# A change to a kernel

A Trainium2 kernel in raw Bass. Each change is traced through the code before it is run; then its result is given, and at the end why.

## The inputs

From the reference program:

~~~python
kernel_name = 'mk_early_fusion_d2_tok_img256_r4_ecc6dc'
~~~

The reference program's inputs, by name, type and shape:

~~~text
x: float32 [8, 1, 1024, 64]
txt: float32 [8, 32, 64]
L0_tok_d_gamma_batched: float32 [1024, 1024]
L0_tok_Wq: float32 [64, 64]
L0_tok_bq: float32 [64]
L0_tok_Wk: float32 [64, 64]
L0_tok_bk: float32 [64]
L0_tok_Wv: float32 [64, 64]
L0_tok_bv: float32 [64]
L0_tok_Wo: float32 [64, 64]
L0_tok_bo: float32 [64]
L0_tok_prelu_a: float32 []
L0_attn_qkv_w: float32 [64, 192]
L0_attn_qkv_b: float32 [192]
L0_attn_proj_w: float32 [64, 64]
L0_attn_proj_b: float32 [64]
L0_attn_rpb_table: float32 [127, 8]
L0_ffn_gate_w: float32 [64, 16]
L0_ffn_gate_b: float32 [16]
L0_ffn_w1: float32 [16, 64, 128]
L0_ffn_b1: float32 [16, 128]
L0_ffn_w2: float32 [16, 128, 64]
L0_ffn_b2: float32 [16, 64]
L0_ffn_gamma: float32 [64]
L0_ffn_beta: float32 [64]
L1_attn_Wq: float32 [64, 64]
L1_attn_Wkv: float32 [128, 64]
L1_attn_Wproj: float32 [64, 64]
L1_attn_bproj: float32 [64]
L1_ffn_ln1_w: float32 [64]
L1_ffn_ln2_w: float32 [64]
L1_ffn_wq: float32 [64, 64]
L1_ffn_wk: float32 [32, 64]
L1_ffn_wv: float32 [32, 64]
L1_ffn_wo: float32 [64, 64]
L1_ffn_router_w: float32 [8, 64]
L1_ffn_w1: float32 [8, 170, 64]
L1_ffn_w2: float32 [8, 64, 170]
L1_ffn_w3: float32 [8, 170, 64]
~~~

## The kernel

This version passes the check below. Parts that the changes do not touch are left out, as marked.

~~~python
from contextlib import ExitStack
import numpy as np
import concourse.bass as bass
from concourse import mybir
F32 = mybir.dt.float32
BF16 = mybir.dt.bfloat16
U32 = mybir.dt.uint32
ALU = mybir.AluOpType
ACT = mybir.ActivationFunctionType
AX = mybir.AxisListType
P = 128
B = 8
TX = 1024
TT = 32
N = TX + TT
C = 64
NT = 9
FULL = 8
NPAD = NT * P
BANK = 512
TH = N // 3
LN_EPS = 1e-5
RMS_EPS = 1e-6
ENGINES = ("sp", "pool", "pe", "act", "dve")
class Names:
    def __init__(self, nc, ctx, const, stage):
        self.nc, self.ctx, self.const, self.stage = nc, ctx, const, stage
        self.side = ("left", "right")[const["building"] % 2]
    def sb(self, name, shape, dt=F32):
        return self.ctx.enter_context(self.nc.sbuf_tensor(f"{self.stage}_{name}", shape, dt, side=self.side))
    def sems(self, *names):
        held, made = self.const["held"][self.const["building"]]
        new = [held.enter_context(self.nc.semaphore(f"{self.stage}_{n}")) for n in names]
        made.extend(new)
        return new
    def pool_dma(self, const, n):
        return [const["ctx"].enter_context(self.nc.semaphore(f"{self.stage}_pool_dma{i}")) for i in range(n)]
# ... lines 38 to 88 left out
def apart(eng, const):
    eng.sem_inc(const["passed"], 1)
def build_constants(nc, const):
    with ExitStack() as ctx:
        zeroed, made = (const["ctx"].enter_context(nc.semaphore(n)) for n in ("cst_zeroed", "cst_made"))
# ... lines 94 to 103 left out
def at_least(eng, sem, value):
    if not isinstance(value, int) or value > 0:
        eng.wait_ge(sem, value)
def by_two(eng, step):
    step(0, 0, True, False)
    for it in range(0, (B - 2) // 2):
        for u in range(2):
            step(it * 2 + (1 + u), (1 + u) % 2, False, False)
    step(B - 1, (B - 1) % 2, False, True)
# ... lines 113 to 118 left out
def arrived(eng, sems, b, par, n=1):
    eng.wait_ge(sems[par], (b // 2 + 1) * 16 * n if isinstance(b, int) else (b - par) * 8 * n + 16 * n)
def token_mix(nc, a, const, ps, h_out):
# ... lines 122 to 125 left out
    ACC, SIDE = (2, 3), (5, 6, 7)
    QK_BANK, V_BANK = (7, 5, 6, 7), 5
    with ExitStack() as ctx:
        nm = Names(nc, ctx, const, "mix")
# ... lines 130 to 166 left out
        S = dict(zip(names, nm.sems(*names)))
# ... lines 168 to 225 left out
                pool.tensor_tensor(xs[:, :, 2, :], xrest[:, :, :], xs[:, :, 1, :], ALU.subtract).then_inc(S["low_made"], 1)
# ... lines 227 to 255 left out
            def values(b, par):
                pe.wait_ge(S["qrest_made"], b * 4 + 2)
                for t in range(nt):
                    for n, (w, xx) in enumerate(((wA, x1), (wB, x1), (wC, x2))):
                        mm = pe.matmul(ps[:, V_BANK, t * C:(t + 1) * C], xx[:, t * P:(t + 1) * P], w[:, V0:V0 + C],
                                       start=n == 0, stop=n == 2)
                mm.then_inc(S["v_mm"], 1)
# ... lines 263 to 291 left out
            def step(b, par, first, last):
                for n in range(NS):
                    scores(b, par, n + 2, last)
                    if n % 2:
                        weigh(b, par, n // 2)
                    beside(b, par, first, last, n, end_parts, front_parts)
# ... lines 298 to 354 left out
            def step(b, par, first, last):
                if not first:
                    end(b - 1, 1 - par)
                    end_rows(b - 1, 1 - par)
                if not last:
                    front(b + 1, 1 - par)
# ... lines 361 to 397 left out
            def values(b, par):
                dve.wait_ge(S["v_mm"], b + 1)
                dve.tensor_tensor(v[:, par, :, :], ps[:, V_BANK, :].rearrange("p (t c) -> p t c", c=C),
                                  bv[:, :].unsqueeze(1).broadcast_to([P, nt, C]), ALU.add).then_inc(S["v_made"], 1)
# ... lines 402 to 410 left out
            def step(b, par, first, last):
                for n in range(NS):
                    dve.wait_ge(S["s_mm"], b * NS + n + 1)
                    at_least(dve, S["pv_mm"], b * nt + n // 2 - 1)
                    dve.tensor_tensor(g[:, n % 4, :], ps[:, n % 2, :], gamT[:, n // 2, (n % 2) * BANK:(n % 2 + 1) * BANK],
                                      ALU.mult).then_inc(S["g_made"], 1)
                    beside(b, par, first, last, n, end_parts, front_parts)
# ... lines 418 to 438 left out
    var_made, root_made, rstd_made = sems
# ... lines 440 to 442 left out
def heads_prep(nc, a, const, ps, h_in, qt_d, kt_d, qs_d, v_d, vt_d):
    H, D = 8, 8
    R = 64
    with ExitStack() as ctx:
        nm = Names(nc, ctx, const, "pre")
        h = nm.sb("h", [P, 2, NT, C])
        bst = nm.sb("bst", [P, NT, 6])
        stats = nm.sb("stats", [P, NT, 2])
        var = nm.sb("var", [P, NT])
        sq = nm.sb("sq", [P, NT])
        rstd = nm.sb("rstd", [P, NT])
        xn = nm.sb("xn", [P, NT, C])
        xT = nm.sb("xT", [C + 1, NPAD])
        w = nm.sb("w", [C + 1, 3 * C])
        qs = nm.sb("qs", [P, NT, H * R], BF16)
        ks = nm.sb("ks", [P, NT, H * R], BF16)
        rest = nm.sb("rest", [P, 5, 2, 2 * C])
        qT = nm.sb("qT", [P, 4, N], BF16)
        kT = nm.sb("kT", [P, 4, N], BF16)
        v = nm.sb("v", [P, 2, NT, H, 32])
        vt = nm.sb("vt", [64, H, 32])
# ... lines 464 to 473 left out
        v_out = nm.sems("v_out0", "v_out1")
# ... lines 475 to 479 left out
        def parts(x, m, slot0, n, step=1):
# ... lines 481 to 600 left out
            def root(b):
                act.wait_ge(var_made, b + 1)
                act.activation(sq[:, :], var[:, :], ACT.Sqrt).then_inc(root_made, 1)
# ... lines 604 to 649 left out
        def _(dve):
# ... lines 651 to 694 left out
            def step(b, par, first, last):
                if not last:
                    norm(b + 1, 1 - par)
                for m in range(NB):
# ... lines 699 to 702 left out
                    for s, (x, has) in enumerate(((qs, 0), (ks, 1))):
                        at_least(dve, low_made, (b - 1) * 2 * NB + 2 * m + s + 1)
                        got = ps[:, 3 + m, 0:n * 3 * C].rearrange("p (t c) -> p t c", c=3 * C)[:, :, s * C:(s + 1) * C]
# ... lines 706 to 746 left out
def attend(nc, a, const, ps, stage, causal, qt_d, kt_d, v_d, vt_d, o_d, corner=None):
# ... lines 748 to 752 left out
    D = 16 if causal else 8
    DV = D + 1
    groups, maxes = third_groups(causal), max_chunks(causal)
    NG, NC, NM = len(groups), sum(len(g) for _, g in groups), len(maxes)
    RING, MRING = 8, 3
    first_chunk = [0]
    for _, g in groups:
# ... lines 760 to 762 left out
    with ExitStack() as ctx:
        nm = Names(nc, ctx, const, stage)
        QW = 2 if causal else 1
        qT = nm.sb("qT", [P, U, 2, N], BF16)
        kT = nm.sb("kT", [P, U, N], BF16)
        ms = nm.sb("ms", [P, NT, QW * P], BF16)
        v = nm.sb("v", [P, U, NT, 2, 32])
        vt = nm.sb("vt", [64, U, 2, 32])
# ... lines 771 to 815 left out
        def _(sp):
# ... lines 817 to 820 left out
            def load(it, u):
                bi, pp = pair_of(it, u)
# ... lines 823 to 825 left out
                heads = [(qT[:, u, :, :], q_in.rearrange("b w p n -> p (b w) n"))] if causal else \
# ... lines 827 to 841 left out
        def _(pool):
# ... lines 843 to 854 left out
            def step(it):
                for u in range(U):
                    pool.wait_ge(o_cp, (it * U + u + 1) * 3)
                    for g in range(4):
                        s, par = g // 2, g % 2
                        bi, pp = pair_of(it, u)
                        r = (2 * pp + s) * DV
                        dst = o_d[bi, par, r:r + DV, :].rearrange("b p n -> (b p) n")
                        pool.dma_start(dst, o[32 * g:32 * g + DV, u % 2, :]).then_inc(stored[u % 2], 16)
# ... lines 864 to 866 left out
        def _(pe):
            enter(pe, const, "pe")
            pe.wait_ge(mask_set if causal else cor_hi, 2 if causal else 3)
            eye = const["eye16"]
            def ring_free(pos, k, last):
                kind, ahead, n = side[pos - MRING]
# ... lines 873 to 906 left out
            def side_step(it, u, pos, last):
                kind, ahead, n = side[pos]
# ... lines 909 to 956 left out
            def values(it, u, g):
# ... lines 958 to 975 left out
            def step(it, last):
                for u in range(U):
                    for g in range(NG):
                        if u == 0 and g == 0:
                            pe.wait_ge(t_cp, (it * U + 1) * QT)
                            scores(it, 0, 0, last)
                        if g + 1 < NG:
                            scores(it, u, g + 1, last)
                        elif u + 1 < U:
                            pe.wait_ge(t_cp, (it * U + u + 2) * QT)
                            scores(it, u + 1, 0, last)
                        values(it, u, g)
# ... lines 988 to 1083 left out
            def step(it, last):
                for u in range(U - 1 if last else U):
                    make(it * U + u + 1, (u + 1) % U)
# ... lines 1087 to 1092 left out
def attend_heads(nc, a, const, ps, qt_d, kt_d, qs_d, v_d, vt_d, o_d, corner):
# ... lines 1094 to 1097 left out
    D = 8
    DV = D + 1
    QT, MRING, PRING = 2, 3, 4
# ... lines 1101 to 1115 left out
    with ExitStack() as ctx:
        nm = Names(nc, ctx, const, stage)
        qT = nm.sb("qT", [P, U, N], BF16)
        qm = nm.sb("qm", [P, 2, N], BF16)
        qs = nm.sb("qs", [P, U, NT, P], BF16)
        kT = nm.sb("kT", [P, U, N], BF16)
# ... lines 1122 to 1124 left out
        vt = nm.sb("vt", [64, U, 2, 32])
# ... lines 1126 to 1154 left out
        def _(sp):
            enter(sp, const, "sp")
            first_loads(sp, const)
            def load(it, u):
                if u == 0:
                    arrived_heads(sp, it)
                bi = bass.ds(it, 1)
# ... lines 1162 to 1179 left out
        def _(pool):
# ... lines 1181 to 1184 left out
            def step(it):
                for u in range(U):
                    pool.wait_ge(o_cp, (it * U + u + 1) * 3)
                    for g in range(4):
                        s, par = g // 2, g % 2
                        r = (2 * u + s) * DV
                        dst = o_d[bass.ds(it, 1), par, r:r + DV, :].rearrange("b p n -> (b p) n")
                        pool.dma_start(dst, o[32 * g:32 * g + DV, u % 2, :]).then_inc(stored[u % 2], 16)
# ... lines 1193 to 1195 left out
        def _(pe):
            enter(pe, const, "pe")
            pe.wait_ge(cor_hi, 3)
            eye = const["eye16"]
            def ring_free(pos, k, last):
                kind, ahead, n = side[pos - MRING]
# ... lines 1202 to 1209 left out
            def max_scores(m, u):
                kind, s, j, c = maxes[m]
# ... lines 1212 to 1237 left out
            def side_step(it, u, pos, last):
                kind, ahead, n = side[pos]
# ... lines 1240 to 1282 left out
            def values(it, u, g):
# ... lines 1284 to 1301 left out
            def step(it, last):
                for u in range(U):
                    for g in range(NG):
                        if u == 0 and g == 0:
                            pe.wait_ge(t_cp, (it * U + 1) * QT)
                            scores(it, 0, 0, last)
                        if g + 1 < NG:
                            scores(it, u, g + 1, last)
                        elif u + 1 < U:
                            pe.wait_ge(t_cp, (it * U + u + 2) * QT)
                            scores(it, u + 1, 0, last)
                        values(it, u, g)
# ... lines 1314 to 1405 left out
            def step(it, last):
                for u in range(U - 1 if last else U):
                    make(it * U + u + 1, (u + 1) % U)
# ... lines 1409 to 1414 left out
def project(nc, a, const, ps, stage, heads, D, o_d, w_in_d, bias_d, res_d, h_out, least=None):
    NO = o_d.shape[1]
    DV = D + 1
    HR = heads * DV
    with ExitStack() as ctx:
        nm = Names(nc, ctx, const, stage)
# ... lines 1421 to 1441 left out
        S = dict(zip(names, nm.sems(*names)))
# ... lines 1443 to 1458 left out
        def _(sp):
# ... lines 1460 to 1466 left out
            def load_rows(b, par):
                bi = bass.ds(b, 1)
# ... lines 1469 to 1471 left out
            def store(b):
                bi = bass.ds(b, 1)
# ... lines 1474 to 1505 left out
                pool.tensor_tensor(xs[:, par, :, 2, :], arest[:, :, :], xs[:, par, :, 1, :], ALU.subtract).then_inc(S["low_made"], 1)
# ... lines 1507 to 1513 left out
            def step(b, par, first, last):
                rest(b, par)
                if not first:
                    back(b - 1, 1 - par)
                low(b, par)
# ... lines 1519 to 1556 left out
            def step(b, par, first, last):
                if not first:
                    stacks(b - 1, 1 - par)
                if not last:
                    front(b + 1, 1 - par)
                if not first:
                    back(b - 1, 1 - par)
# ... lines 1564 to 1587 left out
            def step(b, par, first, last):
                hi(b, par)
                if not first:
                    back(b - 1, 1 - par)
                mid(b, par)
# ... lines 1593 to 1601 left out
        def _(dve):
# ... lines 1603 to 1610 left out
            def front(b, par):
                dve.wait_ge(S["ot_mm"], b + 1)
                for i, (t0, t1) in enumerate(SPAN):
                    n = rows(t0)
                    got = ps[0:n, t0 // 7, (t0 % 7) * HR:(t0 % 7 + t1 - t0) * HR].rearrange("p (a d) -> p a d", d=DV)
# ... lines 1616 to 1622 left out
                for i, (t0, t1) in enumerate(SPAN):
                    n = rows(t0)
                    got = ps[0:n, t0 // 7, (t0 % 7) * HR:(t0 % 7 + t1 - t0) * HR].rearrange("p (a d) -> p a d", d=DV)
# ... lines 1626 to 1642 left out
            def step(b, par, first, last):
                if not last:
                    add_parts(b + 1, 1 - par)
                    front(b + 1, 1 - par)
                if not first:
                    back(b - 1, 1 - par)
# ... lines 1649 to 1660 left out
MT = 6
# ... lines 1662 to 1664 left out
def moe(nc, a, const, ps, stage, relu, E, h_in, outer, h_out, gate_w, gate_b, norm_w, w1_d, b1_d, w3_d, w2_d, b2_d,
# ... lines 1666 to 1682 left out
    with ExitStack() as ctx:
        nm = Names(nc, ctx, const, stage)
# ... lines 1685 to 1698 left out
        stats = nm.sb("stats", [P, MT, 2])
        var = nm.sb("var", [P, MT])
        sq = nm.sb("sq", [P, MT])
        rstd = nm.sb("rstd", [P, MT])
        cen = nm.sb("cen", [P, MT, C])
        xn = nm.sb("xn", [P, 2, MT, C])
# ... lines 1705 to 1741 left out
        S = dict(zip(names, nm.sems(*names)))
        h_sem = nm.sems("h_in0", "h_in1")
        block = const["block"]
        WB, SIDE, ACC = 4, 6, 7
# ... lines 1746 to 1814 left out
            def step(k, par, first, last):
                if not last and not (isinstance(k, int) and k == MK - 2):
                    sp.wait_ge(S["xn_made"], k + 1)
                    load(k + 2, par)
                if k == MK - 1:
                    ahead(sp, const)
                end_rows(k)
                if not first:
                    store(k - 1)
# ... lines 1824 to 1855 left out
            def step(k, par, first, last):
                for n in range(NH):
                    beside(k, par, first, last, n, end_parts, ())
# ... lines 1859 to 1945 left out
            def step(k, par, first, last):
                for n in range(NH):
                    two, one = over(k, par, n + 2, last), over(k, par, n + 1, last)
                    if two:
                        up1(two)
                    if one:
                        spread(one)
                        if not relu:
                            up3(one)
                    down(k, par, n)
                    beside(k, par, first, last, n, end_parts, route_parts)
# ... lines 1957 to 1972 left out
        def _(act):
            enter(act, const, "act")
            def root(j, par):
                act.wait_ge(S["var_made"], j + 1)
                act.activation(sq[:, :], var[:, :], ACT.Sqrt).then_inc(S["root_made"], 1)
# ... lines 1978 to 1995 left out
            def step(k, par, first, last):
                for n in range(NH):
                    m, r = hr(n), (par * NH + n) % RING
                    act.wait_ge(S["z_mm"], k * NH + n + 1)
                    at_least(act, S["g_made" if relu else "sw_made"], k * NH + n - RING + 1)
                    if relu:
                        zb = 2 * r
                        act.activation(act1[0:m, r, :, :], ps[0:m, zb:zb + 2, 0:EN], ACT.Relu, bias=b1[0:m, n:n + 1])\
                            .then_inc(S["act_made"], 1)
                    else:
                        act.activation(act1[0:m, r, :, :], ps[0:m, 0:2, 0:EN], ACT.Silu).then_inc(S["act_made"], 1)
                    beside(k, par, first, last, n, end_parts, route_parts)
# ... lines 2008 to 2014 left out
        def _(dve):
            enter(dve, const, "dve")
            def made(j, name):
                dve.wait_ge(S[name], j + 1)
# ... lines 2019 to 2048 left out
                    dve.tensor_tensor(xn[:, par, :, :], cen[:, :, :], scale, ALU.mult).then_inc(S["xn_made"], 1)
# ... lines 2050 to 2054 left out
            def top_(j, par):
                made(j, "lg_mm")
                got = ps[:, SIDE, 0:MT * E].rearrange("p (t e) -> p t e", e=E)
# ... lines 2058 to 2118 left out
            def add(j, par):
# ... lines 2120 to 2139 left out
                dve.tensor_scalar(var2[:, :], stats2[:, :, 1], LN_EPS, None, ALU.add).then_inc(S["var2_made"], 1)
# ... lines 2141 to 2196 left out
def linear_attn(nc, a, const, ps, h_in, o_d):
    H, D = 8, 8
    DV = D + 1
    with ExitStack() as ctx:
        nm = Names(nc, ctx, const, "lin")
        h = nm.sb("h", [P, 2, NT, C])
        bst = nm.sb("bst", [P, NT, 6])
        stats = nm.sb("stats", [P, NT, 2])
        var = nm.sb("var", [P, NT])
        sq = nm.sb("sq", [P, NT])
        rstd = nm.sb("rstd", [P, NT])
        xn = nm.sb("xn", [P, NT, C])
        xT = nm.sb("xT", [C, N])
# ... lines 2210 to 2224 left out
        S = dict(zip(names, nm.sems(*names)))
# ... lines 2226 to 2237 left out
        def _(sp):
# ... lines 2239 to 2241 left out
            def load(b, par):
                arrived_rows(sp, b)
                bi = bass.ds(b, 1)
                sp.dma_start(h[:, par, 0:FULL, :], h_b[bi, 0:TX, :].rearrange("b (t p) c -> p (b t) c", p=P)).then_inc(h_sem[par], 16)
                sp.dma_start(h[0:TT, par, FULL, :], h_b[bi, TX:N, :].rearrange("b n c -> (b n) c")).then_inc(h_sem[par], 16)
            def step(b, par, ahead):
                if ahead:
                    sp.wait_ge(S["xn_made"], (b + 1) * NT)
                    load(b + 2, par)
# ... lines 2251 to 2263 left out
        def _(pe):
# ... lines 2265 to 2275 left out
            def step(b, par, first, last):
# ... lines 2277 to 2286 left out
                for j in range(3):
                    pe.matmul(ps[0:C, j, 0:TH], wq[:, :], xT[:, j * TH:(j + 1) * TH], start=True, stop=True)\
# ... lines 2289 to 2303 left out
            by_two(pe, step)
        @block.scalar
        def _(act):
            enter(act, const, "act")
            def root(b):
                act.wait_ge(S["var_made"], b + 1)
                act.activation(sq[:, :], var[:, :], ACT.Sqrt).then_inc(S["root_made"], 1)
            def copy_turned(b):
                at_least(act, S["q_mm"], b * 3)
                for c in range(3):
                    n = min(4 * P, N - 4 * c * P)
                    act.wait_ge(S["xt_mm"], b * 3 + c + 1)
                    act.activation(xT[:, 4 * c * P:4 * c * P + n], ps[0:C, 3 + c, 0:n], ACT.Identity)\
                        .then_inc(S["xt_cp"], 1)
            def step(b, par, first, last):
                if not last:
                    root(b + 1)
                at_least(act, S["cx_mm"], b)
                for c, (t0, t1) in enumerate(TILES):
                    n = rows(t0)
                    act.wait_ge(S["kneg_made"], b * 3 + c + 1)
                    act.activation(va[0:n, t0:t1, 0:C],
                                   ps[0:n, 3 + c, 0:(t1 - t0) * P].rearrange("p (t c) -> p t c", c=P)[:, :, C:P],
                                   ACT.Identity).then_inc(S["va_made"], 1)
                    act.activation(kexp[0:n, t0:t1, :], kneg[0:n, t0:t1, :], ACT.Exp).then_inc(S["kexp_made"], 1)
# ... lines 2329 to 2337 left out
            root(0)
            copy_turned(0)
            by_two(act, step)
        @block.vector
        def _(dve):
            enter(dve, const, "dve")
            def made(k, name):
                dve.wait_ge(S[name], k + 1)
            def measure(b, par):
                arrived(dve, h_sem, b, par, 2)
                for t in range(NT):
                    st = dve.bn_stats(bst[:, t, :], h[:, par, t, :])
                st.then_inc(S["st_made"], 1)
                made(b, "st_made")
                apart(dve, const)
                for t in range(NT):
                    st = dve.bn_aggr(stats[:, t, :], bst[:, t, :])
                st.then_inc(S["agg_made"], 1)
                made(b, "agg_made")
                dve.tensor_scalar(var[:, :], stats[:, :, 1], LN_EPS, None, ALU.add).then_inc(S["var_made"], 1)
            def norm(b, par):
                made(b, "root_made")
                dve.reciprocal(rstd[:, :], sq[:, :]).then_inc(S["rstd_made"], 1)
                made(b, "rstd_made")
                at_least(dve, S["xt_mm"], b * 3)
                for t in range(NT):
                    dve.tensor_scalar(xn[:, t, :], h[:, par, t, :], stats[:, t, 0:1], rstd[:, t:t + 1], ALU.subtract,
                                      ALU.mult).then_inc(S["xn_made"], 1)
            def step(b, par, first, last):
                if not last:
                    measure(b + 1, 1 - par)
                for c, (t0, t1) in enumerate(TILES):
                    n = rows(t0)
                    dve.wait_ge(S["kv_mm"], b * 3 + c + 1)
                    k = ps[0:n, 3 + c, 0:(t1 - t0) * P].rearrange("p (t c) -> p t c", c=P)[:, :, 0:C]
                    dve.tensor_scalar(kneg[0:n, t0:t1, :], k, 0.0, None, ALU.min).then_inc(S["kneg_made"], 1)
# ... lines 2374 to 2376 left out
                for c, (t0, t1) in enumerate(TILES):
                    n = rows(t0)
                    k = ps[0:n, 3 + c, 0:(t1 - t0) * P].rearrange("p (t c) -> p t c", c=P)[:, :, 0:C]
                    dve.wait_ge(S["kexp_made"], b * 3 + c + 1)
                    dve.scalar_tensor_tensor(kf[0:n, t0:t1, :], k, 0.0, kexp[0:n, t0:t1, :], ALU.max, ALU.add)\
# ... lines 2382 to 2386 left out
                for j in range(3):
                    dve.wait_ge(S["qexp_made"], b * 3 + j + 1)
                    dve.scalar_tensor_tensor(qf[:, j * TH:(j + 1) * TH], ps[0:C, j, 0:TH], 0.0,
                                             qexp[:, j * TH:(j + 1) * TH], ALU.max, ALU.add).then_inc(S["qf_made"], 1)
                made(b, "cx_mm")
                dve.tensor_tensor(cb[:, :, 0:D], ps[0:C, 6, 0:C].rearrange("c (h d) -> c h d", d=D), block_of[:, :, 0:D],
                                  ALU.mult).then_inc(S["cb_made"], 1)
                dve.tensor_tensor(cb[:, :, D], ps[0:C, 6, C:C + 1].broadcast_to([C, H]), block_of[:, :, D], ALU.mult)\
                    .then_inc(S["cb_made"], 1)
            measure(0, 0)
            norm(0, 0)
            by_two(dve, step)
# ... lines 2399 to 2401 left out
def causal_prep(nc, a, const, ps, h_in, u_d, qt_d, kt_d, v_d, vt_d):
    HQ, HK, D = 4, 2, 16
    HR = HQ + HK
    with ExitStack() as ctx:
        nm = Names(nc, ctx, const, "cpr")
        h = nm.sb("h", [P, 2, NT, C])
        bst = nm.sb("bst", [P, NT, 6])
        stats = nm.sb("stats", [P, NT, 2])
        var = nm.sb("var", [P, 2, NT])
# ... lines 2411 to 2418 stand in the diff
        w = nm.sb("w", [C, 2 * C])
        cos = nm.sb("cos", [P, NT, D])
        sin = nm.sb("sin", [P, NT, D])
        straight = nm.sb("straight", [P, NT, HR, D])
        turned = nm.sb("turned", [P, NT, HR, D])
        rq = nm.sb("rq", [P, NT, HQ, D])
        rk = nm.sb("rk", [P, NT, HK, D])
        dq = nm.sb("dq", [P, NT * HQ, D])
# ... lines 2427 to 2440 stand in the diff
        block = const["block"]
# ... lines 2442 to 2447 stand in the diff
        def fetch(sp):
            for dst, src in ((w[:, :], a["L1_ffn_wqkvT"]), (nw[:, :], a["L1_ffn_ln1_w"].rearrange("(o c) -> o c", o=1)
                                                            .broadcast_to([P, C])),
                             (cos[:, :, :], a["rope_cos"]), (sin[:, :, :], a["rope_sin"])):
                sp.dma_start(dst, src).then_inc(S["w_in"], 16)
        yield fetch
        arrived_rows = const["ready"]
        @block.sync
        def _(sp):
# ... lines 2457 to 2459 left out
            def load(b, par):
                arrived_rows(sp, b)
                bi = bass.ds(b, 1)
                sp.dma_start(h[:, par, 0:FULL, :], h_b[bi, 0:TX, :].rearrange("b (t p) c -> p (b t) c", p=P)).then_inc(h_sem[par], 16)
                for r in (0, TT):
                    sp.dma_start(h[r:r + TT, par, FULL, :], h_b[bi, TX:N, :].rearrange("b n c -> (b n) c")).then_inc(h_sem[par], 16)
            def step(b, par, more):
                bi = bass.ds(b, 1)
                if b == B - 1:
                    ahead(sp, const)
# ... lines 2470 to 2480 stand in the diff
        @block.gpsimd
        def _(pool):
            enter(pool, const, "pool")
            pool.memset(h[:, :, FULL, :], 0.0).then_inc(S["zeroed"], 1)
            pool.memset(qs[:, :, :, :], 0.0).then_inc(S["zeroed"], 1)
            pool.memset(ks[:, :, :, :], 0.0).then_inc(S["zeroed"], 1)
            pool.memset(v[:, :, :, :, :], 0.0).then_inc(S["zeroed"], 1)
            pool.wait_ge(S["zeroed"], 5)
            pool.memset(v[:, :, :, :, D:D + 1], 1.0).then_inc(S["ones_set"], 1)
            pool.memset(ks[:, :, :, 6 * D:6 * D + 3], 1.0).then_inc(S["ones_set"], 1)
            tidy(pool, const)
            def step(b, par, first, last):
                bi = bass.ds(b, 1)
                pool.wait_ge(S["u_made"], b * NT + NT)
                pool.dma_start(u_b[bi, 0:TX, :].rearrange("b (t p) c -> p (b t) c", p=P), u[:, par, 0:FULL, :]).then_inc(u_out[par], 16)
                pool.dma_start(u_b[bi, TX:N, :].rearrange("b n c -> (b n) c"), u[0:TT, par, FULL, :]).then_inc(u_out[par], 16)
                pool.wait_ge(S["vt_made"], b * 4 + 4)
                pool.wait_ge(S["v_made"], b * 6 + 6)
                for k in range(HK):
                    pool.dma_start(v_d[bi, k].rearrange("b p (t s d) -> (b p) t s d", s=2, d=32), v[:, k, :, :, :])\
                        .then_inc(S["v_out"], 16)
                pool.dma_start(vt_d[bi].rearrange("b p n -> (b p) n"), vt[:, :, :, :].rearrange("p k s d -> p (k s d)"))\
                    .then_inc(S["v_out"], 16)
            by_two(pool, step)
        @block.tensor
        def _(pe):
# ... lines 2507 to 2541 stand in the diff
            def root(b):
                act.wait_ge(S["var_made"], b + 1)
                act.activation(sq[:, 0, :], var[:, 0, :], ACT.Sqrt).then_inc(S["root_made"], 1)
            def root2(b):
                act.wait_ge(S["var2_made"], b + 1)
# ... lines 2547 to 2593 stand in the diff
            def made(k, name):
                dve.wait_ge(S[name], k + 1)
            dve.memset(vt[:, :, :, :], 0.0).then_inc(S["zeroed"], 1)
            dve.wait_ge(S["zeroed"], 5)
            for s in range(2):
                dve.memset(vt[s * TT:(s + 1) * TT, :, s, D:D + 1], 1.0)
            dve.wait_ge(S["w_in"], 64)
            dve.tensor_scalar(w[:, 0:C], w[:, 0:C], 0.25, None, ALU.mult).then_inc(S["w_scaled"], 1)
            dve.wait_ge(S["ones_set"], 2)
            def measure(b, par):
# ... lines 2604 to 2607 left out
                made(b, "st_made")
                apart(dve, const)
                for t in range(NT):
                    st = dve.bn_aggr(stats[:, t, :], bst[:, t, :])
                st.then_inc(S["agg_made"], 1)
                made(b, "agg_made")
                dve.tensor_scalar(var[:, 0, :], stats[:, :, 1], LN_EPS, None, ALU.add).then_inc(S["var_made"], 1)
            def norm1(b, par):
                made(b, "root_made")
                dve.reciprocal(rstd[:, 0, :], sq[:, 0, :]).then_inc(S["rstd_made"], 1)
                made(b, "rstd_made")
                if not (isinstance(b, int) and b < 2):
                    dve.wait_ge(u_out[par], (b - par) * 16)
# ... lines 2621 to 2634 stand in the diff
                for t in range(NT):
# ... lines 2636 to 2648 stand in the diff
                    for lo, hi in ((0, half), (half, 0)):
                        dve.tensor_tensor(turned[:, t0:t1, :, lo:lo + half], got[:, :, :, hi:hi + half],
                                          sin[:, t0:t1, lo:lo + half].unsqueeze(2).broadcast_to([P, n, HR, half]), ALU.mult)\
                            .then_inc(S["tu_rope"], 1)
                    dve.wait_ge(S["st_rope"], b * 3 + c + 1)
                    dve.wait_ge(S["tu_rope"], b * 6 + 2 * c + 2)
                    for x, h0, h1 in ((rq, 0, HQ), (rk, HQ, HR)):
# ... lines 2656 to 2662 stand in the diff
                    dve.tensor_tensor(y[:, :, :], flat[i], slots(x, slot, 1)[:, :, 0, :], ALU.subtract)\
                        .then_inc(S["rest_made"], 1)
                for i, (x, y, has, slot) in enumerate(((qs, dq, 3, 5), (ks, dk, 2, 0))):
# ... lines 2666 to 2686 stand in the diff
            sp.wait_ge(S["v_out"], 48 * (b + 1))
            sp.wait_ge(u_out[b % 2], 32 * (b // 2 + 1))
        yield ready
def _rope(n, d):
    inv = 1.0 / 10000.0 ** (np.arange(0, d, 2, dtype=np.float32) / d)
    f = np.outer(np.arange(n, dtype=np.float32), inv)
    emb = np.concatenate([f, f], axis=-1)
    cos, sin = np.cos(emb).astype(np.float32), np.sin(emb).astype(np.float32)
    sin[:, :d // 2] *= -1
    out = np.zeros((2, NT * P, d), np.float32)
    out[0, :n], out[1, :n] = cos, sin
# ... lines 2698 to 2739 left out
def program(nc, a, out):
    with ExitStack() as ctx:
        ps = ctx.enter_context(nc.psum_tensor("ps", [P, 8, BANK], F32))
        const = {
            "eye": ctx.enter_context(nc.sbuf_tensor("eye", [P, P], F32)),
            "eye16": ctx.enter_context(nc.sbuf_tensor("eye16", [P, P], BF16)),
            "ctx": ctx,
            "passed": ctx.enter_context(nc.semaphore("passed")),
            "tidied": ctx.enter_context(nc.semaphore("tidied")),
            "done": {x: ctx.enter_context(nc.semaphore(f"done_{x}")) for x in ENGINES},
            "held": {}, "fetch": {}, "ready": None, "building": 0, "no": 0,
        }
        def dram(name, shape, dt=F32):
            return nc.dram_tensor(name, shape, dt, kind="Internal").ap()
        hid = [dram(f"hidden_{i}", [B * N, C]) for i in range(5)]
        qt_d = dram("qt_d", [B, 4, P, N], BF16)
        kt_d = dram("kt_d", [B, 4, P, N], BF16)
# ... lines 2757 to 2768 left out
        stages = (
            token_mix(nc, a, const, ps, hid[0]),
            heads_prep(nc, a, const, ps, hid[0], qt_d, kt_d, qs_d, v_d, vt_d),
            attend_heads(nc, a, const, ps, qt_d, kt_d, qs_d, v_d, vt_d, o_d, a["corner"]),
# ... lines 2773 to 2783 left out
        def build(no):
# ... lines 2785 to 2787 left out
            if const["fetch"][no] is None:
# ... lines 2789 to 2817 left out
~~~

## The check

Each version is built for the chip and then run in the instruction-level simulator with its race detector on. The run must end, and the outputs must be finite and agree with the reference within bounds. A version can fail by a data race, a semaphore race, a deadlock, NaN or inf, wrong values, a read of memory that it has not written, or a refusal by the build. The simulator fills memory that was never written with NaN and refuses most reads of bytes that still belong to an earlier tile.

## Change 1, to the kernel above

~~~diff
--- before.py
+++ after.py
@@ -2411,8 +2411,8 @@
         sq = nm.sb("sq", [P, 2, NT])
         rstd = nm.sb("rstd", [P, 2, NT])
         u = nm.sb("u", [P, 2, NT, C])
-        usq = nm.sb("usq", [P, NT, C])
-        ssq = nm.sb("ssq", [P, NT])
+        rsq = nm.sb("rsq", [P, NT])
+        msq = nm.sb("msq", [P, NT])
         xn = nm.sb("xn", [P, NT, C])
         nw = nm.sb("nw", [P, C])
         xT = nm.sb("xT", [C, NPAD])
@@ -2427,14 +2427,14 @@
         dk = nm.sb("dk", [P, NT * HK, D])
         qs = nm.sb("qs", [P, NT, HQ, P], BF16)
         ks = nm.sb("ks", [P, NT, HK, P], BF16)
-        qT = nm.sb("qT", [P, HQ, N], BF16)
-        kT = nm.sb("kT", [P, HK, N], BF16)
+        qT = nm.sb("qT", [P, 2, HQ, N], BF16)
+        kT = nm.sb("kT", [P, 2, HK, N], BF16)
         v = nm.sb("v", [P, HK, NT, 2, 32])
         vt = nm.sb("vt", [64, HK, 2, 32])
         names = ("w_in", "w_scaled", "zeroed", "ones_set", "st_made", "agg_made", "var_made", "root_made",
-                 "rstd_made", "u_made", "usq_made", "ssq_made", "var2_made", "root2_made", "rstd2_made", "xn_made",
+                 "rstd_made", "u_made", "rsq_made", "msq_made", "var2_made", "root2_made", "rstd2_made", "xn_made",
                  "xt_mm", "xt_cp", "qkv_mm", "st_rope", "tu_rope", "r_made", "v_made", "vt_made", "hi_made", "rest_made",
-                 "mid_made", "low_made", "qt_mm", "q_cp", "k_cp", "tail_cp", "q_out", "k_out")
+                 "mid_made", "low_made", "turn_mm", "dve_cp", "act_cp", "q_out", "k_out")
         S = dict(zip(names, nm.sems(*names)))
         S["v_out"], *u_out = nm.pool_dma(const, 3)
         h_sem = nm.sems("h_in0", "h_in1")
@@ -2442,6 +2442,15 @@
         h_b = h_in.rearrange("(b n) c -> b n c", n=N)
         u_b = u_d.rearrange("(b n) c -> b n c", n=N)
         TILES = [(0, 4), (4, 8), (8, 9)]
+        XT, QKV, TURN = 0, 2, 5
+        TURNS = (("q", 0, "dve"), ("q", 2, "act"), ("q", 1, "dve"), ("q", 3, "act"), ("k", 0, "act"), ("k", 1, "act"),
+                 (None, None, "dve"))
+        NTURN = len(TURNS)
+        by_engine = {e: [n for n, (_, _, x) in enumerate(TURNS) if x == e] for e in ("dve", "act")}
+        def copied(n):
+            b, c = divmod(n, NTURN)
+            e = TURNS[c][2]
+            return S[f"{e}_cp"], b * len(by_engine[e]) + by_engine[e].index(c) + 1
         def slots(x, slot0, n, step=1):
             t = x[:, :, :, :].rearrange("p t h r -> p (t h) r")[:, :, slot0 * D:6 * D]
             return t.rearrange("p a (s d) -> p a s d", d=D)[:, :, 0:(n - 1) * step + 1:step, :]
@@ -2470,11 +2479,10 @@
                 if more:
                     sp.wait_ge(S["u_made"], (b + 1) * NT)
                     load(b + 2, par)
-                sp.wait_ge(S["q_cp"], b * HQ + HQ)
-                sp.wait_ge(S["tail_cp"], b * 2 + 2)
-                sp.dma_start(qt_d[bi].rearrange("b u w p n -> p (b u w) n"), qT[:, :, :]).then_inc(S["q_out"], 16)
-                sp.wait_ge(S["k_cp"], b * HK + HK)
-                sp.dma_start(kt_d[bi].rearrange("b u p n -> p (b u) n"), kT[:, :, :]).then_inc(S["k_out"], 16)
+                for e in ("dve", "act"):
+                    sp.wait_ge(S[f"{e}_cp"], (b + 1) * len(by_engine[e]))
+                sp.dma_start(qt_d[bi].rearrange("b u w p n -> p (b u w) n"), qT[:, par, :, :]).then_inc(S["q_out"], 16)
+                sp.dma_start(kt_d[bi].rearrange("b u p n -> p (b u) n"), kT[:, par, :, :]).then_inc(S["k_out"], 16)
             load(0, 0)
             load(1, 1)
             two_ahead(sp, step)
@@ -2507,35 +2515,50 @@
             enter(pe, const, "pe")
             pe.wait_ge(S["w_in"], 64)
             pe.wait_ge(S["w_scaled"], 1)
-            for b in range(0, B):
-                pe.wait_ge(S["tail_cp"], b * 2)
-                pe.wait_ge(S["k_cp"], b * HK)
+            def rows_turn(b):
                 for t in range(NT):
+                    c = t // 4
+                    if t % 4 == 0:
+                        at_least(pe, S["xt_cp"], b * 3 + (1 if c == 2 else 0))
                     pe.wait_ge(S["xn_made"], b * NT + t + 1)
-                    apart(pe, const)
-                    mm = pe.transpose(ps[0:C, t // 4, (t % 4) * P:(t % 4 + 1) * P], xn[:, t, :], const["eye"][:, :])
+                    mm = pe.transpose(ps[0:C, XT + c % 2, (t % 4) * P:(t % 4 + 1) * P], xn[:, t, :], const["eye"][:, :])
                     if t % 4 == 3 or t == NT - 1:
                         mm.then_inc(S["xt_mm"], 1)
+            def heads(b):
+                at_least(pe, S["tu_rope"], b * 6)
+                at_least(pe, S["st_rope"], b * 3)
+                at_least(pe, S["v_made"], b * 6)
+                at_least(pe, S["vt_made"], b * 4)
                 for t in range(NT):
-                    pe.wait_ge(S["xt_cp"], b * 3 + t // 4 + 1)
-                    mm = pe.matmul(ps[:, 3 + t // 4, (t % 4) * P:(t % 4 + 1) * P], xT[:, t * P:(t + 1) * P], w[:, :],
+                    if t % 4 == 0:
+                        pe.wait_ge(S["xt_cp"], b * 3 + t // 4 + 1)
+                    mm = pe.matmul(ps[:, QKV + t // 4, (t % 4) * P:(t % 4 + 1) * P], xT[:, t * P:(t + 1) * P], w[:, :],
                                    start=True, stop=True)
                     if t % 4 == 3 or t == NT - 1:
                         mm.then_inc(S["qkv_mm"], 1)
+            def stacks_turn(b):
                 pe.wait_ge(S["low_made"], b * 2 + 2)
-                pe.wait_ge(S["v_made"], b * 6 + 6)
-                for c in range(HR + 1):
-                    if c < HR:
-                        src, i = (qs, c) if c < HQ else (ks, c - HQ)
-                        bank = ps[:, c, :].bitcast(BF16)
+                for c, (kind, i, _) in enumerate(TURNS):
+                    n = b * NTURN + c
+                    if n >= 3:
+                        pe.wait_ge(*copied(n - 3))
+                    bank = ps[:, TURN + n % 3, :].bitcast(BF16)
+                    if kind is not None:
+                        src = qs if kind == "q" else ks
                         for t in range(FULL):
                             mm = pe.transpose(bank[:, t * P:(t + 1) * P], src[:, t, i, :], const["eye16"][:, :])
                     else:
-                        bank = ps[:, c, :].bitcast(BF16)
-                        for i in range(HR):
-                            src, j = (qs, i) if i < HQ else (ks, i - HQ)
-                            mm = pe.transpose(bank[:, i * TT:(i + 1) * TT], src[0:TT, FULL, j, :], const["eye16"][0:TT, 0:TT])
-                    mm.then_inc(S["qt_mm"], 1)
+                        for x in range(HR):
+                            src, y = (qs, x) if x < HQ else (ks, x - HQ)
+                            mm = pe.transpose(bank[:, x * TT:(x + 1) * TT], src[0:TT, FULL, y, :], const["eye16"][0:TT, 0:TT])
+                    mm.then_inc(S["turn_mm"], 1)
+            rows_turn(0)
+            heads(0)
+            for b in range(B):
+                if b + 1 < B:
+                    rows_turn(b + 1)
+                    heads(b + 1)
+                stacks_turn(b)
         @block.scalar
         def _(act):
             enter(act, const, "act")
@@ -2547,47 +2570,61 @@
                 act.activation(sq[:, 1, :], var[:, 1, :], ACT.Sqrt).then_inc(S["root2_made"], 1)
             def values(b, c):
                 t0, t1 = TILES[c]
-                act.wait_ge(S["r_made"], b * 6 + 2 * c + 2)
-                got = ps[:, 3 + c, 0:(t1 - t0) * P].rearrange("p (t c) -> p t c", c=P)
+                act.wait_ge(S["qkv_mm"], b * 3 + c + 1)
+                got = ps[:, QKV + c, 0:(t1 - t0) * P].rearrange("p (t c) -> p t c", c=P)
                 for k in range(HK):
                     act.activation(v[:, k, t0:t1, :, 0:D],
                                    got[:, :, 96 + k * D:96 + (k + 1) * D].unsqueeze(2).broadcast_to([P, t1 - t0, 2, D]),
                                    ACT.Identity).then_inc(S["v_made"], 1)
-            def step(b, par, first, last):
+            def rows_turned(b):
                 for c in range(3):
                     n = min(4, NT - 4 * c) * P
                     act.wait_ge(S["xt_mm"], b * 3 + c + 1)
-                    act.activation(xT[:, 4 * c * P:4 * c * P + n], ps[0:C, c, 0:n], ACT.Identity).then_inc(S["xt_cp"], 1)
-                if not last:
-                    root(b + 1)
-                act.wait_ge(S["v_out"], b * 16 * 3)
-                act.wait_ge(S["qt_mm"], b * (HR + 1))
-                for c in range(2):
+                    if c == 0:
+                        at_least(act, S["qkv_mm"], b * 3)
+                    act.activation(xT[:, 4 * c * P:4 * c * P + n], ps[0:C, XT + c % 2, 0:n], ACT.Identity).then_inc(S["xt_cp"], 1)
+            def step(b, par, first, last):
+                at_least(act, S["v_out"], b * 16 * 3)
+                for c in range(3):
                     values(b, c)
+                for s in range(2):
+                    for k in range(HK):
+                        act.activation(vt[s * TT:(s + 1) * TT, k, s, 0:D],
+                                       ps[s * TT:(s + 1) * TT, QKV + 2, 96 + k * D:96 + (k + 1) * D], ACT.Identity)\
+                            .then_inc(S["vt_made"], 1)
+                at_least(act, S["turn_mm"], b * NTURN)
                 act.wait_ge(S["r_made"], b * 6 + 6)
                 act.activation(slots(qs, 0, 3), rq[:, :, :, :].rearrange("p t h d -> p (t h) d").unsqueeze(2)
                                .broadcast_to([P, NT * HQ, 3, D]), ACT.Identity).then_inc(S["hi_made"], 1)
                 act.activation(slots(ks, 1, 3, 2), rk[:, :, :, :].rearrange("p t h d -> p (t h) d").unsqueeze(2)
                                .broadcast_to([P, NT * HK, 3, D]), ACT.Identity).then_inc(S["hi_made"], 1)
-                values(b, 2)
-                for s in range(2):
-                    for k in range(HK):
-                        act.activation(vt[s * TT:(s + 1) * TT, k, s, 0:D],
-                                       ps[s * TT:(s + 1) * TT, 5, 96 + k * D:96 + (k + 1) * D], ACT.Identity)\
-                            .then_inc(S["vt_made"], 1)
                 if not last:
-                    root2(b + 1)
+                    rows_turned(b + 1)
                 for i, (x, y, slot, step, n) in enumerate(((qs, dq, 3, 1, NT * HQ), (ks, dk, 2, 2, NT * HK))):
                     act.wait_ge(S["rest_made"], b * 2 + i + 1)
                     act.activation(slots(x, slot, 2, step), y[:, :, :].unsqueeze(2).broadcast_to([P, n, 2, D]), ACT.Identity)\
                         .then_inc(S["mid_made"], 1)
-                act.wait_ge(S["k_out"], b * 16)
-                for c in range(HQ, HR):
-                    act.wait_ge(S["qt_mm"], b * (HR + 1) + c + 1)
-                    act.activation(kT[:, c - HQ, 0:TX], ps[:, c, :].bitcast(BF16), ACT.Identity).then_inc(S["k_cp"], 1)
+                if b + 2 < B:
+                    root(b + 2)
+                if b >= 2:
+                    act.wait_ge(S["q_out"], (b - 1) * 16)
+                    act.wait_ge(S["k_out"], (b - 1) * 16)
+                for c in by_engine["act"]:
+                    kind, i, _ = TURNS[c]
+                    n = b * NTURN + c
+                    act.wait_ge(S["turn_mm"], n + 1)
+                    dst = qT if kind == "q" else kT
+                    act.activation(dst[:, par, i, 0:TX], ps[:, TURN + n % 3, :].bitcast(BF16), ACT.Identity)\
+                        .then_inc(S["act_cp"], 1)
+                if b + 2 < B:
+                    root2(b + 2)
             root(0)
             root2(0)
-            by_two(act, step)
+            rows_turned(0)
+            root(1)
+            root2(1)
+            for b in range(B):
+                step(b, b % 2, b == 0, b == B - 1)
         @block.vector
         def _(dve):
             enter(dve, const, "dve")
@@ -2621,14 +2658,14 @@
                 for t in range(NT):
                     dve.tensor_scalar(u[:, par, t, :], h[:, par, t, :], stats[:, t, 0:1], rstd[:, 0, t:t + 1], ALU.subtract,
                                       ALU.mult).then_inc(S["u_made"], 1)
-                dve.wait_ge(S["u_made"], b * NT + NT)
-                dve.tensor_tensor(usq[:, :, :], u[:, par, :, :], u[:, par, :, :], ALU.mult).then_inc(S["usq_made"], 1)
-                made(b, "usq_made")
-                dve.tensor_reduce(ssq[:, :], usq[:, :, :], AX.X, ALU.add).then_inc(S["ssq_made"], 1)
-                made(b, "ssq_made")
-                dve.tensor_scalar(var[:, 1, :], ssq[:, :], 1.0 / C, RMS_EPS, ALU.mult, ALU.add).then_inc(S["var2_made"], 1)
+                dve.tensor_tensor(rsq[:, :], rstd[:, 0, :], rstd[:, 0, :], ALU.mult).then_inc(S["rsq_made"], 1)
+                made(b, "rsq_made")
+                dve.tensor_tensor(msq[:, :], rsq[:, :], stats[:, :, 1], ALU.mult).then_inc(S["msq_made"], 1)
+                made(b, "msq_made")
+                dve.tensor_scalar(var[:, 1, :], msq[:, :], RMS_EPS, None, ALU.add).then_inc(S["var2_made"], 1)
             def norm2(b, par):
                 made(b, "root2_made")
+                dve.wait_ge(S["u_made"], b * NT + NT)
                 dve.reciprocal(rstd[:, 1, :], sq[:, 1, :]).then_inc(S["rstd2_made"], 1)
                 made(b, "rstd2_made")
                 at_least(dve, S["xt_mm"], b * 3)
@@ -2636,13 +2673,11 @@
                     dve.scalar_tensor_tensor(xn[:, t, :], u[:, par, t, :], rstd[:, 1, t:t + 1], nw[:, :], ALU.mult, ALU.mult)\
                         .then_inc(S["xn_made"], 1)
             def step(b, par, first, last):
-                if not last:
-                    measure(b + 1, 1 - par)
                 half = D // 2
                 for c, (t0, t1) in enumerate(TILES):
                     n = t1 - t0
                     dve.wait_ge(S["qkv_mm"], b * 3 + c + 1)
-                    got = ps[:, 3 + c, 0:n * P].rearrange("p (t c) -> p t c", c=P)[:, :, 0:HR * D]\
+                    got = ps[:, QKV + c, 0:n * P].rearrange("p (t c) -> p t c", c=P)[:, :, 0:HR * D]\
                         .rearrange("p t (h d) -> p t h d", d=D)
                     dve.tensor_tensor(straight[:, t0:t1, :, :], got, cos[:, t0:t1, :].unsqueeze(2)
                                       .broadcast_to([P, n, HR, D]), ALU.mult).then_inc(S["st_rope"], 1)
@@ -2656,7 +2691,7 @@
                         dve.tensor_tensor(x[:, t0:t1, :, :], straight[:, t0:t1, h0:h1, :], turned[:, t0:t1, h0:h1, :],
                                           ALU.add).then_inc(S["r_made"], 1)
                 if not last:
-                    norm1(b + 1, 1 - par)
+                    norm2(b + 1, 1 - par)
                 flat = [x[:, :, :, :].rearrange("p t h d -> p (t h) d") for x in (rq, rk)]
                 for i, (x, y, slot) in enumerate(((qs, dq, 0), (ks, dk, 1))):
                     dve.wait_ge(S["hi_made"], b * 2 + i + 1)
@@ -2666,21 +2701,30 @@
                     dve.wait_ge(S["mid_made"], b * 2 + i + 1)
                     dve.tensor_tensor(slots(x, slot, 1)[:, :, 0, :], y[:, :, :], slots(x, has, 1)[:, :, 0, :], ALU.subtract)\
                         .then_inc(S["low_made"], 1)
-                if not last:
-                    norm2(b + 1, 1 - par)
-                dve.wait_ge(S["q_out"], b * 16)
-                for c in range(HQ):
-                    dve.wait_ge(S["qt_mm"], b * (HR + 1) + c + 1)
-                    dve.tensor_copy(qT[:, c, 0:TX], ps[:, c, :].bitcast(BF16)).then_inc(S["q_cp"], 1)
-                dve.wait_ge(S["qt_mm"], (b + 1) * (HR + 1))
-                dve.wait_ge(S["k_out"], b * 16)
-                for x, h0, h1 in ((qT, 0, HQ), (kT, HQ, HR)):
-                    dve.tensor_copy(x[:, :, TX:N], ps[:, HR, :].bitcast(BF16)[:, h0 * TT:h1 * TT]
-                                    .rearrange("p (u n) -> p u n", n=TT)).then_inc(S["tail_cp"], 1)
+                if b + 2 < B:
+                    measure(b + 2, par)
+                    norm1(b + 2, par)
+                if b >= 2:
+                    dve.wait_ge(S["q_out"], (b - 1) * 16)
+                    dve.wait_ge(S["k_out"], (b - 1) * 16)
+                for c in by_engine["dve"]:
+                    kind, i, _ = TURNS[c]
+                    n = b * NTURN + c
+                    dve.wait_ge(S["turn_mm"], n + 1)
+                    bank = ps[:, TURN + n % 3, :].bitcast(BF16)
+                    if kind is not None:
+                        dve.tensor_copy(qT[:, par, i, 0:TX], bank).then_inc(S["dve_cp"], 1)
+                    else:
+                        dve.tensor_copy(qT[:, par, :, TX:N], bank[:, 0:HQ * TT].rearrange("p (u n) -> p u n", n=TT))
+                        dve.tensor_copy(kT[:, par, :, TX:N], bank[:, HQ * TT:HR * TT].rearrange("p (u n) -> p u n", n=TT))\
+                            .then_inc(S["dve_cp"], 1)
             measure(0, 0)
             norm1(0, 0)
             norm2(0, 0)
-            by_two(dve, step)
+            measure(1, 1)
+            norm1(1, 1)
+            for b in range(B):
+                step(b, b % 2, b == 0, b == B - 1)
         def ready(sp, b):
             for x in (S["q_out"], S["k_out"]):
                 sp.wait_ge(x, 16 * (b + 1))
~~~

### Trace

1. Diff in order.
- `usq`/`ssq` give way to `rsq`/`msq` (36 B per partition each).
- `qT`, `kT` gain a leading 2, indexed by `par`.
- Semaphores `q_cp`, `k_cp`, `tail_cp`, `qt_mm` go; `turn_mm`, `dve_cp`, `act_cp` come in.
- PSUM map: `XT` in banks 0-1, `QKV` in 2-4, `TURN` in 5-7.
- `copied(n)` maps a turn to its copy semaphore and value.
- SP stores wait for both copy counts.
- PE is split into `rows_turn`, `heads` and `stacks_turn`, one batch ahead.
- ACT: `values` waits on `qkv_mm` instead of `r_made`; `rows_turned` is new; four copies per batch; `root(b + 2)`, `root2(b + 2)`.
- DVE: mean square from `rstd` and the variance; `norm2(b + 1)` moved; `measure`/`norm1(b + 2)`; three copy groups per batch.

2. New statistics. `rsq = rstd*rstd`, `msq = rsq*stats[:, :, 1]`. The mean of `u` squared is the variance times `rstd` squared, so the formula holds. `rstd_made`, `rsq_made` and `msq_made` waits separate the dependent pairs. The removed `u_made` wait returns in `norm2`, before `u` is read. `stats` is rewritten by `measure(b + 2)` after `norm2(b + 1)` has waited for `u_made` of b+1. The reads are closed by that wait and, for `msq`, by the `msq_made` wait.

3. `copied(n)`. The DVE list is [0, 2, 6] and the ACT list [1, 3, 4, 5]. For b=0, c=0, `n` = 3 waits `copied(0)`, which is `dve_cp` >= 1. For b=1, c=0, n=7 waits `copied(4)`, which is `act_cp` >= 3; turn 4 sits third in ACT's list. Banks are 5 + n%3, and readers use the same n. The counts agree: SP waits 3(b+1) and 4(b+1).

4. Does the look-ahead deadlock? Prologue: ACT `root(0)`, `root2(0)`, `rows_turned(0)`, `root(1)`, `root2(1)`; DVE `measure(0)`, `norm1(0)`, `norm2(0)`, `measure(1)`, `norm1(1)`. PE `rows_turn(0)` at c=2 needs `xt_cp` >= 1, which ACT gives after `xt_mm` 1. In step 0 DVE ropes, then `norm2(1)` with `root2_made` 2 already given. PE `rows_turn(1)` follows, ACT `rows_turned(1)` follows the hi parts, and `heads(1)` needs `tu_rope` 6, `st_rope` 3, `v_made` 6, `vt_made` 4, all made earlier in step 0. Then `stacks_turn(0)` needs `low_made` 2, which needs ACT's mid parts after `rows_turned(1)`. No cycle.

5. Middle and last trips. DVE `measure(b + 2)` needs `h` of b+2, which SP loads in step b after `u_made` (b+1)*9 and before waiting for copies of b. SP has then finished step b-1, whose copies precede DVE's step b. At b=7, no norm, row turn or measure runs ahead, and `stacks_turn(7)` ends PE. The schedule progresses.

6. WAR on banks 0-1 and `xT`. `rows_turn` waits `xt_cp` b*3, or b*3+1 before bank 0 is reused at c=2. ACT waits `qkv_mm` b*3 before rewriting `xT`. Both are ordered.

7. WAR on banks 2-4 for PE. `heads(b)` waits the full previous counts of `tu_rope`, `st_rope`, `v_made` and `vt_made`, so all readers have ended before PE writes.

8. Are the readers of banks 2-4 ordered against each other? Before the change ACT had `act.wait_ge(S["r_made"], b * 6 + 2 * c + 2)`. `r_made` comes after `st_rope` and `tu_rope` are waited for, so DVE had finished reading bank 3+c before ACT read it. Now ACT has `act.wait_ge(S["qkv_mm"], b * 3 + c + 1)` and DVE has `dve.wait_ge(S["qkv_mm"], b * 3 + c + 1)`. At b=0, c=0 both are released by `qkv_mm` >= 1. DVE reads in columns 0:96 of each 128-column tile in bank 2 with three instructions; ACT reads in columns 96:128 of bank 2 with two, over all 128 partitions.

9. Could something else order them at b=0? ACT's `root2(1)` waits `var2_made` 2, DVE's last instruction before step 0. Then ACT runs one Sqrt and enters `step(0)`, with `at_least(act, S["v_out"], 0)` issuing nothing. DVE enters its rope at the same time. ACT next waits for DVE only at `r_made` 6, after all three `values` and the `vt` reads. DVE's rope waits on no ACT semaphore. Nothing orders either side, for c=0, 1 or 2.

10. Are disjoint columns safe? The Trainium skill's PSUM page says two different engines on one bank and 32-partition quadrant collide whatever the columns, and counts ScalarE reads against VectorE reads; readers then mostly get wrong data. Here bank and quadrants are the same. DVE has three passes per bank over up to 384 elements, and ACT reads banks 2, 3, 4 in quick succession. Overlap in time is very likely, and as nothing orders these reads, this is a PSUM bank conflict in the first batch. The `vt` reads of bank 4 carry the same exposure.

11. Output double buffer. At b=2 both copiers wait `q_out` >= 16 before rewriting `qT[:, 0]`. SP issues batch 1's store after batch 1's copies, and those wait for no `q_out` (`if b >= 2`). So stores 0 and 1 can both be in flight on the single `q_out`. Can store 1's increments meet that wait? The DMA page warns that two DMAs in flight on one semaphore can satisfy a partial count early, and completion is not FIFO per issuer. The old code waited `b * 16`, keeping one in flight. Nothing replaces that; `k_out` and `ready`'s `16 * (b + 1)` share the fault. It is a real semaphore race, first met at batch 2.

12. Remaining places. The tail bank is read by DVE alone. The first tail copy carries no increment, but the second, on the same FIFO engine, does. The `qs`/`ks` rewrite waits `turn_mm` b*7. `u` is guarded by `u_out[par]`: for b+2=7 it waits 96, three batches of 32. `qT`/`kT` add 12,672 B against 2,304 B freed; the neighbouring stages' totals are left out.

13. Weighing. Two faults stand: unordered ACT and DVE reads of banks 2-4, from batch 0, and the shared `q_out`/`k_out` count, from batch 2. The first is met earlier and recurs every batch. Should the run's checks ignore read against read, the semaphore race would be expected instead. The forecast is a PSUM bank conflict between `values` and the rope reads.

Verdict before the run: it fails with a data race (chance of passing: 13 in 100).

### Result

The version failed with a data race.

~~~text
PsumBankConflict: PSUM bank conflict (core 0): Activation READ(ps) and the earlier DVE READ(ps) both use PSUM bank 2, partitions 0-31, and nothing orders them: the earlier instruction is DVE instruction #3590 and engine Activation is only synchronized with DVE instructions through #3587.
Prior Instruction I-32775 : DVE TensorTensor out=[dt.float32@cpr_turned_set+8:[[864, 128], [16, 24], [1, 8]]] in=[dt.float32@ps_set+1024:[[4096, 128], [128, 4], [16, 6], [1, 8]], dt.float32@cpr_sin_set+8:[[144, 128], [16, 4], [0, 6], [1, 8]]] op=AluOpType.mult  update:S[cpr_tu_rope]++1
Current Instruction I-32342 : ACT Activation wait:S[cpr_qkv_mm]>=1 out=[dt.float32@cpr_v_set:[[1152, 128], [32, 8], [1, 16]]] in=[dt.float32@ps_set+1120:[[4096, 128], [128, 4], [0, 2], [1, 16]], 0, 1, 0] func=ActivationFunctionType.Identity  update:S[cpr_v_made]++1
~~~

## Trying a fix

Steps 8 to 10 found it: the Activation read at `ps_set+1120` waits only `cpr_qkv_mm` >= 1 and meets DVE #3590's read at `ps_set+1024`. `values` must wait for `r_made` again; step 11's unordered stores also need SP to finish each store first.

~~~diff
--- before.py
+++ after.py
@@ -2482,4 +2482,6 @@
                 for e in ("dve", "act"):
                     sp.wait_ge(S[f"{e}_cp"], (b + 1) * len(by_engine[e]))
+                at_least(sp, S["q_out"], b * 16)
+                at_least(sp, S["k_out"], b * 16)
                 sp.dma_start(qt_d[bi].rearrange("b u w p n -> p (b u w) n"), qT[:, par, :, :]).then_inc(S["q_out"], 16)
                 sp.dma_start(kt_d[bi].rearrange("b u p n -> p (b u) n"), kT[:, par, :, :]).then_inc(S["k_out"], 16)
@@ -2571,5 +2573,5 @@
             def values(b, c):
                 t0, t1 = TILES[c]
-                act.wait_ge(S["qkv_mm"], b * 3 + c + 1)
+                act.wait_ge(S["r_made"], b * 6 + 2 * c + 2)
                 got = ps[:, QKV + c, 0:(t1 - t0) * P].rearrange("p (t c) -> p t c", c=P)
                 for k in range(HK):
~~~

Each `r_made` count follows DVE's three reads of its bank, so `values` and the `vt` reads come after them. Store b starts after store b-1's increments, which closes every wait on `q_out` and `k_out`, `ready` included. DVE's rope waits on nothing later in ACT's step, so no cycle appears, and no space is added. What remains is a third fault hidden in left-out lines, such as `two_ahead` or the removed `apart`; passing is likelier. Chance of passing: 82 in 100.

The patched version passed the check.

The run confirms that both hunks together pass; neither was tested alone, and the patched version was not run on a chip. It cures the bank fault, with slightly more order than needed, since `r_made` also covers DVE's two adds. It gives up early `v` reads beside the rope and the overlap of two batches' stores. The stores did not strictly need SP's wait: one semaphore for each half of `qT` and `kT` would also keep the counts apart. The body of `apart` and its removal are printed, but whether anything waits for `passed` rests on left-out lines, as does `two_ahead`.

## Why change 1 failed

The rule is the collision rule of the Trainium skill's PSUM page: two engines on one bank and quadrant at once collide, reads against reads included. Before the change, ACT's wait on `r_made` protected these reads, because DVE issues those adds only after its own `st_rope` and `tu_rope` waits. If the two reads overlapped on a chip, the page gives error status 1004 and mostly wrong data (not run).

The trace in hindsight. Steps 8 to 10 decided it. Recounted: 12,672 B, `u_out` 96 and `copied(4)` = `act_cp` 3 all hold. Step 3 has a slip: turn `n` = 3 is b=0, c=3, not c=0; its wait on `copied(0)`, `dve_cp` >= 1, is right. Step 12's 2,304 B is `usq` alone; with `ssq` out and `rsq` and `msq` in, the net freed is 2,268 B. Step 5 says that the copies of step b-1 precede DVE's step b; DVE's own do, but ACT's last ones may still run. They wait for nothing in DVE's step b, so no cycle follows. None of these slips touches the verdict.

Step 11's second fault is shown by neither run. In the patched version SP waits `b * 16` on both before it issues store b, so each later increment follows those that an earlier wait counts. The waits for `(b - 1) * 16` and those in `ready` are covered alike, while the two halves of `qT` and `kT` remain. The SBUF total in step 12 rests on left-out lines.

To carry over. When a wait on another engine's result is replaced by an earlier event so that two engines can access one PSUM bank sooner, check that something still orders their accesses wherever they share a 32-partition quadrant of that bank; disjoint columns and read-only access do not help.
